# A change to a kernel

A Trainium2 kernel in raw Bass. Each change is traced through the code before it is run; then its result is given, and at the end why.

## The inputs

From the reference program:

~~~python
kernel_name = 'mk_prb_d1_jaxref_r8_3d9be5'
~~~

The reference program's inputs, by name, type and shape:

~~~text
L0_attn_x: float32 [16, 256, 128]
L0_attn_Wq: float32 [8, 8]
L0_attn_Wk: float32 [8, 8]
L0_attn_Wv: float32 [8, 8]
L0_ffn_gate_w: float32 [128, 16]
L0_ffn_gate_b: float32 [16]
L0_ffn_w1: float32 [16, 128, 176]
L0_ffn_b1: float32 [16, 176]
L0_ffn_w3: float32 [16, 128, 176]
L0_ffn_b3: float32 [16, 176]
L0_ffn_w2: float32 [16, 176, 128]
L0_ffn_b2: float32 [16, 128]
L0_ffn_sw1: float32 [128, 352]
L0_ffn_sb1: float32 [352]
L0_ffn_sw3: float32 [128, 352]
L0_ffn_sb3: float32 [352]
L0_ffn_sw2: float32 [352, 128]
L0_ffn_sb2: float32 [128]
~~~

## The kernel

This version passes the check below. Lines that stand in the diff are not repeated here, as marked.

~~~python
import concourse.bass as bass
from concourse import mybir
from contextlib import ExitStack
ALU = mybir.AluOpType
ACT = mybir.ActivationFunctionType
AX = mybir.AxisListType
F32 = mybir.dt.float32
BF16 = mybir.dt.bfloat16
I32 = mybir.dt.int32
U32 = mybir.dt.uint32
P = 128
C, T = 16, 256
N = C * T
NT = N // P
GT = 4
NG = NT // GT
GW = GT * P
H, D = 16, 8
NE, F = 16, 176
FH = F // 2
F2 = 2 * F
# ... lines 22 to 39 stand in the diff
class Chain:
    def __init__(self, eng, sem):
        self.eng, self.sem, self.base, self.n = eng, sem, 0, 0
    def did(self, ins):
        ins.then_inc(self.sem, 1)
        self.n += 1
    def sync(self, ins=None):
        if ins is not None:
            self.did(ins)
        self.eng.wait_ge(self.sem, self.base + self.n)
    def turn(self, start, it, per):
        self.base, self.n = start + it * per, 0
    def after(self, total):
        self.base, self.n = 0, total
def build(nc, d):
    ctx = ExitStack()
    with ctx:
        def sb(name, shape, dt=F32):
            return ctx.enter_context(nc.sbuf_tensor(name, shape, dt))
        def sem(name):
            return ctx.enter_context(nc.semaphore(name))
        xslot = nc.dram_tensor("xslot", (NS * P, ROW), F32).ap()
        ydram = nc.dram_tensor("ydram", (NY, P), F32).ap()
        bdram = nc.dram_tensor("bdram", (3, NBIAS), BF16).ap()
        kc = sb("kc", [P, KW])
        ubf = sb("ubf", [P, P], BF16)
        obf = sb("obf", [P, P], BF16)
# ... lines 67 to 74 stand in the diff
        rstd = sb("rstd", [P, NT])
        xsum = sb("xsum", [P, C])
        wqk = sb("wqk", [P, 3, P])
        wbd = sb("wbd", [P, 3, P])
# ... lines 79 to 85 stand in the diff
        sbc = sb("sbc", [P, NB, 2])
        fw = sb("fw", [P, NS * ROW])
        fill = fw[:, :].rearrange("p (s r) -> p s r", r=ROW)
        w13 = fw[:, 0:NE * F2]
        w2 = fw[0:FH, NE * F2:NE * (F2 + 2 * P)]
        braw = sb("braw", [P, NBIAS // P])
        bres = sb("bres", [P, NBIAS // P])
        bprt = sb("bprt", [P, 3, NBIAS // P], BF16)
        bsp = sb("bsp", [3, NBIAS], BF16)
        Vb = sb("Vb", [P, C, P])
        lg = sb("lg", [P, NT, NE])
# ... lines 97 to 103 stand in the diff
        m2 = sb("m2", [P, NT, NE])
        mbf = sb("mbf", [P, NT, NE], BF16)
        tj = sb("tj", [P, NE, NT])
        gj = sb("gj", [P, NE, NT])
        one = sb("one", [P, NE * NT])
        slot = sb("slot", [P, NT, NE])
        sm = sb("sm", [P, 8, NT])
        se = sb("se", [P, 8, NE])
        ntl = sb("ntl", [P, NE], I32)
        idx = sb("idx", [P, 2, NT], I32)
        ecmp = sb("ecmp", [1, NS, NE])
        emf = sb("emf", [1, NS])
        emi = sb("emi", [1, NS], I32)
# ... lines 117 to 130 stand in the diff
        MX, MX2, R1, R2, SUM, CW1, CW2 = range(7)
        NEX, TLF, PIN, BAS, OFF = range(5)
        ident = kc[:, K_ID:K_ID + P]
        rev_b = kc[:, K_REV:K_REV + NE].rearrange("p (a e) -> p a e", a=1).to_broadcast([P, NT, NE])
        def over_e(col):
            return col.rearrange("p (t a) -> p t a", a=1).to_broadcast([P, NT, NE])
        l_x = [sem(f"l_x{g}") for g in range(NG)]
        x_in = sem("x_in")
        l_kc, l_ws, l_sh, l_w13, l_w2, l_b = (sem(n) for n in ("l_kc", "l_ws", "l_sh", "l_w13", "l_w2", "l_b"))
# ... lines 140 to 180 stand in the diff
            return not fixed or 0 <= j < NS
# ... lines 182 to 187 stand in the diff
                if g == 0:
# ... lines 189 to 196 stand in the diff
            sp.dma_start(sw2[0:96, 2, :], d["sw2"][256:SF, :]).then_inc(l_sh, 16)
            sp.dma_start(sbc[:, 0:2, :], d["sb_a"]).then_inc(l_sh, 16)
            sp.dma_start(sbc[0:96, 2:3, :], d["sb_b"]).then_inc(l_sh, 16)
            for g in range(NG):
                sp.wait_ge(l_x[g], 16)
                sp.sem_inc(x_in, 1)
# ... lines 203 to 215 stand in the diff
                    sp.wait_ge(r_meta, j - UN + 1)
                sp.dma_start(RX[:, u, :], xs_v[j]).then_inc(d_rx[u], 16)
            for u in range(UN):
                load(u, u, None)
            with sp.Fori(0, NS // UN - 1) as it:
                for u in range(UN):
# ... lines 222 to 241 stand in the diff
            def gate():
                pool.sem_inc(p_gate, 1)
            pool.memset(one[:], 1.0)
            ch.did(pool.memset(fw[:, :], 0.0))
            pool.wait_ge(l_kc, 16)
            ch.sync()
            ch.did(pool.tensor_copy(fill[:, :, P:P + 1].bitcast(I32),
                                    kc[:, K_PAD:K_PAD + NS].bitcast(I32).rearrange("p (s a) -> p s a", a=1)))
            ch.did(pool.tensor_copy(XR[:, :, P:P + 1].bitcast(I32),
                                    kc[:, K_TOK:K_TOK + NT].bitcast(I32).rearrange("p (s a) -> p s a", a=1)))
# ... lines 252 to 275 stand in the diff
                    turn = (j + 1) // UN if fixed else None
                    pool.wait_ge(d_rx[v], 16 * (turn + 1) if fixed else j_turn(j, u, 1) * 16 + 16)
                    pool.wait_ge(d_y[v], 16 * turn if fixed else j_turn(j, u, 1) * 16)
                    gate()
                    pool.tensor_copy(meta[:, v, :], RX[:, v, P:ROW]).then_inc(r_meta, 1)
                if has(j - 3, fixed):
                    v = (u - 3) % UN
                    pool.wait_ge(r_y, j - 2)
                    pool.wait_ge(r_meta, j - 2)
                    gate()
# ... lines 286 to 299 stand in the diff
            with dve.Fori(0, NG) as g:
                dve.wait_ge(x_in, g + 1)
# ... lines 302 to 311 stand in the diff
            ch.did(dve.tensor_tensor(mean, me, mo, ALU.add))
            ch.sync(dve.tensor_tensor(var, ve, vo, ALU.add))
            ch.did(dve.tensor_tensor(dm, dm, dm, ALU.mult))
# ... lines 315 to 351 stand in the diff
            dve.tensor_tensor(lg[:], psL, gb[:].rearrange("p (a e) -> p a e", a=1).to_broadcast([P, NT, NE]),
                              ALU.add).then_inc(s_lg, 1)
            mxa = se[:, 6:8, :].rearrange("p a e -> p (a e)")
            ch.did(dve.tensor_reduce(mxa, psS.rearrange("p c r -> p r c"), AX.X, ALU.max))
            dve.wait_ge(s_lg, 1)
            ch.sync(dve.tensor_reduce(sm[:, MX, :], lg[:], AX.X, ALU.max))
            dve.tensor_tensor(ex[:], lg[:], over_e(sm[:, MX, :]), ALU.subtract).then_inc(s_dl, 1)
            dve.tensor_tensor(sd[:], psS, mxa.rearrange("p (a r) -> p a r", a=1).to_broadcast([P, C, 2 * H]),
                              ALU.subtract).then_inc(s_ds, 1)
            def pick(logits, mx, r, m):
                ch.sync(dve.tensor_tensor(eq[:], logits[:], over_e(sm[:, mx, :]), ALU.is_equal))
                ch.sync(dve.tensor_tensor(eq[:], eq[:], rev_b, ALU.mult))
                ch.sync(dve.tensor_reduce(sm[:, r, :], eq[:], AX.X, ALU.max))
                ch.sync(dve.tensor_tensor(m[:], over_e(sm[:, r, :]), rev_b, ALU.is_equal))
            pick(lg, MX, R1, m1)
            ch.sync(dve.scalar_tensor_tensor(out=lg2[:].rearrange("p t e -> p (t e)"), in0=m1[:].rearrange("p t e -> p (t e)"),
                                             scalar=-BIG, in1=lg[:].rearrange("p t e -> p (t e)"), op0=ALU.mult, op1=ALU.add))
            ch.sync(dve.tensor_reduce(sm[:, MX2, :], lg2[:], AX.X, ALU.max))
            pick(lg2, MX2, R2, m2)
            dve.tensor_tensor(mbf[:], m1[:], m2[:], ALU.add).then_inc(s_m, 1)
            dve.wait_ge(s_exg, 1)
            ch.did(dve.tensor_reduce(sm[:, SUM, :], ex[:], AX.X, ALU.add))
            ch.sync(dve.tensor_tensor(eq[:], ex[:], m2[:], ALU.mult))
            ch.did(dve.tensor_reduce(sm[:, CW2, :], eq[:], AX.X, ALU.add))
# ... lines 376 to 381 stand in the diff
            ch.did(dve.tensor_tensor_scan(gjf, one[:], tjf, 0.0, ALU.mult, ALU.add))
            ch.sync(dve.tensor_reduce(se[:, NEX, :], tj[:], AX.X, ALU.add))
            ch.did(dve.tensor_tensor(gj[:], gj[:], tj[:], ALU.subtract))
            ch.sync(dve.tensor_scalar(ntl[:], se[:, NEX, :], 127.0, None, ALU.add))
            ch.sync(dve.tensor_scalar(ntl[:], ntl[:], 7, None, ALU.arith_shift_right))
            ch.sync(dve.tensor_copy(se[:, TLF, :], ntl[:]))
            ch.sync(dve.tensor_tensor_scan(se[:, PIN, :], one[:, 0:NE], se[:, TLF, :], 0.0, ALU.mult, ALU.add))
            ch.sync(dve.tensor_tensor(se[:, BAS, :], se[:, PIN, :], se[:, TLF, :], ALU.subtract))
            ch.sync(dve.scalar_tensor_tensor(out=se[:, OFF, :], in0=se[:, BAS, :], scalar=float(P),
                                             in1=gj[:, :, 0], op0=ALU.mult, op1=ALU.subtract))
            ch.sync(dve.tensor_tensor(slot[:], gj[:].rearrange("p e t -> p t e"),
                                      se[:, OFF:OFF + 1, :].to_broadcast([P, NT, NE]), ALU.add))
            ch.sync(dve.tensor_tensor(slot[:], slot[:], PS[:, 6, :].rearrange("p (t e) -> p t e", e=NE), ALU.add))
            ch.did(dve.tensor_tensor(eq[:], slot[:], m1[:], ALU.mult))
            ch.sync(dve.tensor_tensor(lg2[:], slot[:], m2[:], ALU.mult))
            ch.did(dve.tensor_reduce(sm[:, R1, :], eq[:], AX.X, ALU.add))
            ch.sync(dve.tensor_reduce(sm[:, R2, :], lg2[:], AX.X, ALU.add))
            dve.tensor_copy(idx[:, 0, :], sm[:, R1, :]).then_inc(s_idx, 1)
            dve.tensor_copy(idx[:, 1, :], sm[:, R2, :]).then_inc(s_idx, 1)
            ch.sync(dve.tensor_tensor(
                ecmp[:], kc[0:1, K_TILE:K_TILE + NS].rearrange("p (s a) -> p s a", a=1).to_broadcast([1, NS, NE]),
# ... lines 403 to 414 stand in the diff
                    dve.tensor_tensor(sS[0:m, b, c, :], sS[0:m, b, c, :], sG[0:m, b, c, :], ALU.mult).then_inc(s_sm, 1)
            def add_z(g, b):
# ... lines 417 to 452 stand in the diff
                if has(j - 0, fixed):
                    b = u % 2
                    dve.wait_ge(r_sg, j + 1)
                    dve.wait_ge(r_at, max(j - 1, 0) if fixed else j - 1)
                    dve.tensor_tensor(ra[:, b, :], sg[:, b, :], PS[:, 2 + b, F:F2], ALU.mult).then_inc(r_a, 1)
                if has(j - 2, fixed):
                    b, v = u % 2, (u - 2) % UN
                    dve.wait_ge(r_dn, j - 1)
                    dve.wait_ge(r_meta, j - 1)
                    if not fixed:
                        dve.wait_ge(d_y[v], j_turn(j, u, -2) * 16)
                    elif j - 2 >= UN:
# ... lines 465 to 503 stand in the diff
            act.activation(pr[:].rearrange("p c r -> p (c r)"), sd[:].rearrange("p c r -> p (c r)"), ACT.Exp,
                           scale=float(P) ** -0.5).then_inc(s_exa, 1)
            for q, bank in enumerate((6, 7, 4, 5)):
                act.wait_ge(s_v, q + 1)
                act.activation(Vb[:, GT * q:GT * q + GT, :].rearrange("p c e -> p (c e)"), PS[:, bank, :],
                               ACT.Copy).then_inc(s_vb, 1)
            def gates(g, b, first):
                for c, (_, m) in enumerate(SCH):
                    k = c % 2 if b == 0 else (c + 1) % 2
                    act.wait_ge(s_up, g * NB + c + 1)
                    if not first:
                        act.wait_ge(s_z, g - 1)
                    act.activation(sS[0:m, b, c, :], PS[0:m, k, :], ACT.Silu, bias=sbc[0:m, c, 0:1]).then_inc(s_sg, 1)
                    act.activation(sG[0:m, b, c, :], PS[0:m, 2 + k, :], ACT.Identity, bias=sbc[0:m, c, 1:2]).then_inc(s_sg, 1)
            act.wait_ge(l_sh, 96)
            gates(0, 0, True)
            gates(1, 1, True)
            with act.Fori(1, NG // 2) as it:
                for b in range(2):
                    gates(it * 2 + b, b, False)
            def run(j, u, fixed):
                if has(j + 1, fixed):
                    b = (u + 1) % 2
                    act.wait_ge(r_tp, j + 2)
                    act.wait_ge(r_up, max(j, 0) if fixed else j)
                    act.activation(rxT[:, b, :], PS[:, b, 0:P], ACT.Copy).then_inc(r_xt, 1)
                if has(j, fixed):
                    b = u % 2
                    act.wait_ge(r_up, j + 1)
                    act.wait_ge(r_a, max(j - 1, 0) if fixed else j - 1)
                    act.activation(sg[:, b, :], PS[:, 2 + b, 0:F], ACT.Silu).then_inc(r_sg, 1)
                if has(j - 1, fixed):
                    b = (u - 1) % 2
                    act.wait_ge(r_at, j)
# ... lines 538 to 585 stand in the diff
                    pe.wait_ge(s_lg, 1)
                    pe.wait_ge(s_ds, 1)
                pe.matmul(PS[:, bank, :], kc[:, K_ONE:K_ONE + P], Qv[:, GT * q:GT * q + GT, :].rearrange("p c e -> p (c e)"),
                          start=True, stop=True).then_inc(s_v, 1)
            def up(g, b, first):
                for c, (f, m) in enumerate(SCH):
                    k = c % 2 if b == 0 else (c + 1) % 2
                    n = g * NB + c
                    if not (first and b == 0 and c < 2):
                        pe.wait_ge(s_sg, 2 * n - 2)
                    xv = xnT[:, bass.ds(g * GW, GW)]
                    pe.matmul(PS[0:m, k, :], sw1[:, f:f + m], xv, start=True, stop=True)
                    pe.matmul(PS[0:m, 2 + k, :], sw3[:, f:f + m], xv, start=True, stop=True).then_inc(s_up, 1)
            def down(g, b, first):
                pe.wait_ge(s_sm, g * NB + NB)
# ... lines 601 to 611 stand in the diff
            pe.wait_ge(k_bf, 1)
            pe.wait_ge(s_m, 1)
            pe.wait_ge(s_vb, C // GT)
# ... lines 615 to 620 stand in the diff
                for b in range(2):
                    up(it * 2 + b, b, False)
                for b in range(2):
# ... lines 624 to 637 stand in the diff
                    pe.wait_ge(d_rx[v], 16 * ((j + 1) // UN + 1) if fixed else j_turn(j, u, 1) * 16 + 16)
                    pe.wait_ge(r_xt, max(j, 0) if fixed else j)
# ... lines 640 to 651 stand in the diff
                    pe.wait_ge(r_att, max(j - 2, 0) if fixed else j - 2)
                    pe.transpose(PS[0:FH, 4 + b, 0:P], ra[:, b, 0:FH], ident)
# ... lines 654 to 660 stand in the diff
                    for k in range(2):
# ... lines 662 to 667 stand in the diff
    k = np.zeros((P, KW), np.float32)
    i, j = np.arange(P)[:, None], np.arange(P)[None, :]
    k[:, K_ID:K_ID + P] = i == j
    k[:, K_BLK:K_BLK + P] = i // D == j // D
    k[:, K_U:K_U + P] = i < j
    k[:, K_ONE:K_ONE + P] = 1
    k[:, K_BO:K_BO + H] = i // D == np.arange(H)[None, :]
# ... lines 675 to 681 stand in the diff
def arrays_of(inp):
    import numpy as np
    a = {n: np.asarray(v) for n, v in inp.items()}
    f = "L0_ffn_"
    w13 = np.concatenate([a[f + "w1"], a[f + "w3"]], axis=2)
    b13 = np.concatenate([a[f + "b1"], a[f + "b3"]], axis=1)
    r = {
        "x": a["L0_attn_x"].reshape(N, P),
        "kc": constants(),
# ... lines 691 to 698 stand in the diff
        "w13": w13.transpose(1, 0, 2).reshape(P, NE * F2),
        "w2": a[f + "w2"].reshape(NE, 2, FH, P).transpose(2, 0, 1, 3).reshape(FH, NE * 2 * P),
    }
    return {n: np.ascontiguousarray(v) for n, v in r.items()}
def program(nc, arrays):
    d = {n: nc.dram_tensor(f"in_{n}", v.shape, mybir.dt.from_np(v.dtype), kind="ExternalInput").ap()
         for n, v in arrays.items()}
    d["out"] = nc.dram_tensor("out_0", (N, P), F32, kind="ExternalOutput").ap()
    build(nc, d)
def kernel(**inputs):
    import concourse.bacc as bacc
    from concourse.bass_utils import run_bass_kernel_spmd
    arrays = arrays_of(inputs)
    nc = bacc.Bacc("TRN2", target_bir_lowering=False, num_devices=1)
    program(nc, arrays)
    r = run_bass_kernel_spmd(nc, [{f"in_{n}": v for n, v in arrays.items()}], core_ids=[0])
    return r.results[0]["out_0"].reshape(C, T, P)
~~~

## The check

Each version is built for the chip and then run in the instruction-level simulator with its race detector on. The run must end, and the outputs must be finite and agree with the reference within bounds. A version can fail by a data race, a semaphore race, a deadlock, NaN or inf, wrong values, a read of memory that it has not written, or a refusal by the build. The simulator fills memory that was never written with NaN and refuses most reads of bytes that still belong to an earlier tile.

## Change 1, to the kernel above

~~~diff
--- before.py
+++ after.py
@@ -22,18 +22,21 @@
 SF = 352
 SCH = [(0, 128), (128, 128), (256, 96)]
 NB = len(SCH)
+CT = C // (NG // 2)
 NS = 80
 UN = 8
 ROW = P + 2
+YL = 4
 EPS = 1e-5
 BIG = 3.0e38
-NBIAS = NE * (F2 + P)
+NBIAS = NE * (F2 + P) + P
 K_ID, K_BLK, K_U, K_ONE = 0, 128, 256, 384
 K_BO = 512
 K_REV = K_BO + H
 K_TILE = K_REV + NE
 K_TOK = K_TILE + NS
-K_PAD = K_TOK + NT
+K_TOK2 = K_TOK + NT
+K_PAD = K_TOK2 + NT
 K_EPS = K_PAD + NS
 KW = K_EPS + 2
 NY = 2 * N + NS * P
@@ -67,8 +70,6 @@
         X = sb("X", [P, NT, P])
         XR = sb("XR", [P, NT, ROW])
         xnT = sb("xnT", [P, N])
-        xns = sb("xns", [P, 2, GT, P])
-        xTs = sb("xTs", [P, 2, GW])
         prod = sb("prod", [P, 2, GW])
         st = sb("st", [P, NT, 6])
         mv = sb("mv", [P, 3, NT])
@@ -79,7 +80,6 @@
         mbd = sb("mbd", [P, P])
         gw = sb("gw", [P, NE])
         gb = sb("gb", [P, NE])
-        sb2 = sb("sb2", [P, P])
         sw1 = sb("sw1", [P, SF])
         sw3 = sb("sw3", [P, SF])
         sw2 = sb("sw2", [P, NB, P])
@@ -97,7 +97,8 @@
         ex = sb("ex", [P, NT, NE])
         sd = sb("sd", [P, C, 2 * H])
         pr = sb("pr", [P, C, 2 * H])
-        at = sb("at", [P, 2, 2, P])
+        at = sb("at", [P, CT, 2, P])
+        alt = sb("alt", [P, NT, 2])
         eq = sb("eq", [P, NT, NE])
         lg2 = sb("lg2", [P, NT, NE])
         m1 = sb("m1", [P, NT, NE])
@@ -117,14 +118,14 @@
         sS = sb("sS", [P, 2, NB, GW])
         sG = sb("sG", [P, 2, NB, GW])
         Qv = sG[:].rearrange("p b c w -> p (b c w)")[:, 0:C * P].rearrange("p (c e) -> p c e", c=C)
-        yl = sS[:].rearrange("p b c w -> p (b c w)")[:, 0:4 * GW].rearrange("p (b k w) -> p b k w", b=2, k=2)
-        ob = sS[:].rearrange("p b c w -> p (b c w)")[:, 4 * GW:6 * GW].rearrange("p (b w) -> p b w", b=2)
+        yl = XR[:].rearrange("p t r -> p (t r)")[:, 0:YL * 2 * GW].rearrange("p (b t k e) -> p b t k e", b=YL, k=2, e=P)
+        ob = sS[:].rearrange("p b c w -> p (b c w)")[:, 0:YL * GW].rearrange("p (b w) -> p b w", b=YL)
         RX = sb("RX", [P, UN, ROW])
         meta = sb("meta", [P, UN, 2])
-        xTs_w = xTs[:].rearrange("p b w -> p (b w)")
-        rxT = xTs_w[:, 0:2 * P].rearrange("p (b w) -> p b w", b=2)
-        sg = xTs_w[:, 2 * P:2 * P + 2 * F].rearrange("p (b w) -> p b w", b=2)
-        ra = xTs_w[:, 2 * P + 2 * F:2 * P + 4 * F].rearrange("p (b w) -> p b w", b=2)
+        prod_w = prod[:].rearrange("p b w -> p (b w)")
+        rxT = prod_w[:, 0:2 * P].rearrange("p (b w) -> p b w", b=2)
+        sg = prod_w[:, 2 * P:2 * P + 2 * F].rearrange("p (b w) -> p b w", b=2)
+        ra = prod_w[:, 2 * P + 2 * F:2 * P + 4 * F].rearrange("p (b w) -> p b w", b=2)
         raT = sb("raT", [FH, 2, 2 * P])
         yb = sb("yb", [P, UN, P])
         PS = ctx.enter_context(nc.psum_tensor("PS", [P, 8, 512], F32))
@@ -140,41 +141,38 @@
         cd, ca, cp = sem("cd"), sem("ca"), sem("cp")
         k_bf, k_wbd, k_mbd, k_bprt = sem("k_bf"), sem("k_wbd"), sem("k_mbd"), sem("k_bprt")
         d_bst, d_bld, d_fill = sem("d_bst"), sem("d_bld"), sem("d_fill")
-        s_var, s_std, s_xn, s_xr, s_tp, s_xt, s_xc = (sem(n) for n in ("s_var", "s_std", "s_xn", "s_xr", "s_tp", "s_xt", "s_xc"))
+        s_st, s_var, s_std, s_xn, s_tp, s_xt = (sem(n) for n in ("s_st", "s_var", "s_std", "s_xn", "s_tp", "s_xt"))
         s_y, s_pr, s_sc = sem("s_y"), sem("s_pr"), sem("s_sc")
         s_lg, s_dl, s_ds, s_exg, s_exa, s_q, s_v, s_vb = (sem(n) for n in ("s_lg", "s_dl", "s_ds", "s_exg", "s_exa", "s_q", "s_v", "s_vb"))
         s_m, s_rk, s_em, s_idx, s_cw = (sem(n) for n in ("s_m", "s_rk", "s_em", "s_idx", "s_cw"))
         s_up, s_sg, s_sm, s_z, s_za = (sem(n) for n in ("s_up", "s_sg", "s_sm", "s_z", "s_za"))
-        s_at, s_ax, s_x2 = sem("s_at"), sem("s_ax"), sem("s_x2")
-        d_sc = [sem("d_sc0"), sem("d_sc1")]
+        s_at, s_ax = sem("s_at"), sem("s_ax")
+        d_sc = [[sem(f"d_sc{k}{h}") for h in range(2)] for k in range(2)]
         d_rx = [sem(f"d_rx{u}") for u in range(UN)]
         d_y = [sem(f"d_y{u}") for u in range(UN)]
         r_meta, r_tp, r_xt, r_up, r_sg, r_a, r_at, r_att, r_dn, r_y = (
             sem(n) for n in ("r_meta", "r_tp", "r_xt", "r_up", "r_sg", "r_a", "r_at", "r_att", "r_dn", "r_y"))
-        d_yl = [sem("d_yl0"), sem("d_yl1")]
-        d_o = [sem("d_o0"), sem("d_o1")]
+        d_yl = [sem(f"d_yl{b}") for b in range(YL)]
+        d_o = [sem(f"d_o{b}") for b in range(YL)]
         p_gate = sem("p_gate")
         s_f1, s_f2 = sem("s_f1"), sem("s_f2")
         x_v = d["x"].rearrange("(t p) e -> p t e", p=P)
         out_v = d["out"].rearrange("(t p) e -> p t e", p=P)
-        y_v = ydram[0:2 * N, :].rearrange("(k t p) e -> k p t e", k=2, p=P)
+        y_v = ydram[0:2 * N, :].rearrange("(p t k) e -> p t k e", t=NT, k=2)
         xs_v = xslot.rearrange("(s p) r -> s p r", p=P)
         def j_turn(j, u, ahead):
             return loop_it[0] + (u + ahead) // UN
         loop_it = [None]
-        def steps(eng, run, chain=None, per=0):
+        def steps(eng, run, top=None):
             turns = (NS - 4) // UN
             for j in range(-1, 3 + UN):
                 run(j, j, True)
-            start = chain.n if chain else 0
             with eng.Fori(1, turns) as it:
                 loop_it[0] = it
-                if chain:
-                    chain.turn(start, it, per)
+                if top:
+                    top(it)
                 for u in range(3, 3 + UN):
                     run(it * UN + u, u, False)
-            if chain:
-                chain.after(start + turns * per)
             for j in range(3 + turns * UN, NS + 4):
                 run(j, j, True)
         def has(j, fixed):
@@ -182,6 +180,7 @@
         block = ctx.enter_context(nc.Block())
         @block.sync
         def _(sp):
+            sp.dma_start(braw[:], d["biases"]).then_inc(l_b, 16)
             sp.dma_start(kc[:], d["kc"]).then_inc(l_kc, 16)
             for g in range(NG):
                 sp.dma_start(X[:, g * GT:(g + 1) * GT, :], x_v[:, g * GT:(g + 1) * GT, :]).then_inc(l_x[g], 16)
@@ -189,8 +188,6 @@
                     sp.dma_start(wqk[:].rearrange("p a b -> p (a b)"), d["wqk"]).then_inc(l_ws, 16)
                     sp.dma_start(gw[:], d["gate_w"]).then_inc(l_ws, 16)
                     sp.dma_start(gb[:], d["gate_b"].to_broadcast([P, NE])).then_inc(l_ws, 16)
-                    sp.dma_start(sb2[:], d["sb2"].to_broadcast([P, P])).then_inc(l_ws, 16)
-                    sp.dma_start(braw[:], d["biases"]).then_inc(l_b, 16)
             sp.dma_start(sw1[:], d["sw1"]).then_inc(l_sh, 16)
             sp.dma_start(sw3[:], d["sw3"]).then_inc(l_sh, 16)
             sp.dma_start(sw2[:, 0:2, :], d["sw2"][0:256, :].rearrange("(c p) n -> p c n", p=P)).then_inc(l_sh, 16)
@@ -203,13 +200,9 @@
             sp.wait_ge(d_fill, 16)
             sp.dma_start(w13, d["w13"]).then_inc(l_w13, 16)
             sp.dma_start(w2, d["w2"]).then_inc(l_w2, 16)
-            sp.wait_ge(k_bprt, 1)
-            for k in range(3):
-                sp.dma_start(bdram[k].rearrange("(p w) -> p w", p=P), bprt[:, k, :]).then_inc(d_bst, 16)
-            sp.wait_ge(d_bst, 48)
-            sp.dma_start(bsp[:], bdram).then_inc(d_bld, 16)
-            sp.wait_ge(d_sc[0], 16 * NT)
-            sp.wait_ge(d_sc[1], 16 * NT)
+            for k in range(2):
+                for h in range(2):
+                    sp.wait_ge(d_sc[k][h], 16 * (NT // 2))
             def load(j, u, turn):
                 if turn is not None:
                     sp.wait_ge(r_tp, j - UN + 1)
@@ -222,20 +215,16 @@
                     load((it + 1) * UN + u, u, it)
             for u in range(UN):
                 sp.wait_ge(d_y[u], 16 * (NS // UN))
-            def fetch(g, b, first):
-                if not first:
-                    sp.wait_ge(s_f2, g - 1)
-                sp.dma_start(yl[:, b, 0, :].rearrange("p (t e) -> p t e", t=GT),
-                             y_v[0][:, bass.ds(g * GT, GT), :]).then_inc(d_yl[b], 16)
-                sp.dma_start(yl[:, b, 1, :].rearrange("p (t e) -> p t e", t=GT),
-                             y_v[1][:, bass.ds(g * GT, GT), :]).then_inc(d_yl[b], 16)
-            fetch(0, 0, True)
-            fetch(1, 1, True)
-            with sp.Fori(0, NG // 2 - 1) as it:
-                for b in range(2):
-                    fetch(it * 2 + 2 + b, b, False)
-            for b in range(2):
-                sp.wait_ge(d_o[b], 16 * (NG // 2))
+            def fetch(g, b):
+                sp.dma_start(yl[:, b], y_v[:, bass.ds(g * GT, GT), :, :]).then_inc(d_yl[b], 16)
+            for b in range(YL):
+                fetch(b, b)
+            with sp.Fori(0, NG // YL - 1) as it:
+                for b in range(YL):
+                    sp.wait_ge(s_f2, it * YL + b + 1)
+                    fetch(it * YL + YL + b, b)
+            for b in range(YL):
+                sp.wait_ge(d_o[b], 16 * (NG // YL))
         @block.gpsimd
         def _(pool):
             ch = Chain(pool, cp)
@@ -252,24 +241,24 @@
             ch.sync()
             pool.dma_start(xslot.rearrange("(p s) r -> p (s r)", p=P),
                            fw[:, :]).then_inc(d_fill, 16)
-            with pool.Fori(0, NG // 2) as it:
-                for b in range(2):
-                    g = it * 2 + b
-                    pool.wait_ge(s_xn, g + 1)
-                    pool.tensor_copy(XR[:, bass.ds(g * GT, GT), 0:P], xns[:, b]).then_inc(s_xr, 1)
-                    pool.wait_ge(s_xt, 2 * g + 2)
-                    pool.tensor_copy(xnT[:, bass.ds(g * GW, GW)], xTs[:, b]).then_inc(s_xc, 1)
+            ch.did(pool.tensor_copy(alt[:, :, 0:1].bitcast(I32),
+                                    kc[:, K_TOK2:K_TOK2 + NT].bitcast(I32).rearrange("p (s a) -> p s a", a=1)))
+            pool.wait_ge(s_xt, 2 * NG)
+            pool.wait_ge(k_wbd, 1)
             pool.tensor_tensor(Qv, xsum[:].rearrange("p (c a) -> p c a", a=1).to_broadcast([P, C, P]),
                                wbd[:, 2:3, :].to_broadcast([P, C, P]), ALU.mult).then_inc(s_q, 1)
-            pool.tensor_tensor(X[:], X[:], sb2[:].rearrange("p (a e) -> p a e", a=1).to_broadcast([P, NT, P]),
-                               ALU.add).then_inc(s_x2, 1)
             pool.wait_ge(d_fill, 16)
             pool.wait_ge(s_idx, 2)
+            pool.wait_ge(s_cw, 2)
             for k in range(2):
-                pool.wait_ge(s_cw, k + 1)
-                for t in range(NT):
-                    pool.indirect_dma_start(xslot, bass.IndirectOffsetOnAxis(ap=idx[:, k, t:t + 1], axis=0),
-                                            XR[:, t, :], None).then_inc(d_sc[k], 16)
+                for h in range(2):
+                    half = slice(h * NT // 2, (h + 1) * NT // 2)
+                    if k == 1:
+                        pool.wait_ge(d_sc[0][h], 16 * (NT // 2))
+                        ch.sync(pool.tensor_copy(XR[:, half, P:ROW], alt[:, half, :]))
+                    for t in range(half.start, half.stop):
+                        pool.indirect_dma_start(xslot, bass.IndirectOffsetOnAxis(ap=idx[:, k, t:t + 1], axis=0),
+                                                XR[:, t, :], None).then_inc(d_sc[k][h], 16)
             def run(j, u, fixed):
                 if has(j + 1, fixed):
                     v = (u + 1) % UN
@@ -286,14 +275,15 @@
                     pool.indirect_dma_start(ydram, bass.IndirectOffsetOnAxis(ap=meta[:, v, 0:1].bitcast(I32), axis=0),
                                             yb[:, v, :], None).then_inc(d_y[v], 16)
             steps(pool, run)
-            with pool.Fori(0, NG // 2) as it:
-                for b in range(2):
-                    g = it * 2 + b
-                    pool.wait_ge(d_yl[b], it * 32 + 32)
-                    pool.tensor_tensor(yl[:, b, 0, :], yl[:, b, 0, :], yl[:, b, 1, :], ALU.add).then_inc(s_f1, 1)
         @block.vector
         def _(dve):
             ch = Chain(dve, cd)
+            dve.wait_ge(l_b, 16)
+            ch.sync(dve.tensor_copy(bprt[:, 0, :], braw[:]))
+            ch.sync(dve.tensor_tensor(bres[:], braw[:], bprt[:, 0, :], ALU.subtract))
+            ch.sync(dve.tensor_copy(bprt[:, 1, :], bres[:]))
+            ch.sync(dve.tensor_tensor(bres[:], bres[:], bprt[:, 1, :], ALU.subtract))
+            dve.tensor_copy(bprt[:, 2, :], bres[:]).then_inc(k_bprt, 1)
             dve.wait_ge(l_kc, 16)
             dve.tensor_copy(ubf[:], kc[:, K_U:K_U + P])
             dve.tensor_copy(obf[:], kc[:, K_ONE:K_ONE + P]).then_inc(k_bf, 1)
@@ -302,10 +292,8 @@
                 for t in range(GT):
                     ins = dve.bn_stats(st[:, bass.ds(g * GT + t, 1), :].rearrange("p a s -> p (a s)"),
                                        X[:, bass.ds(g * GT + t, 1), :].rearrange("p a s -> p (a s)"))
-                ch.turn(0, g, 1)
-                ch.did(ins)
-            ch.after(NG)
-            ch.sync()
+                ins.then_inc(s_st, 1)
+            dve.wait_ge(s_st, NG)
             me, mo, ve, vo = (st[:, :, k] for k in (1, 4, 2, 5))
             mean, var, dm = mv[:, 0, :], mv[:, 1, :], mv[:, 2, :]
             ch.did(dve.tensor_tensor(dm, me, mo, ALU.subtract))
@@ -315,37 +303,26 @@
             ch.did(dve.tensor_scalar(mean, mean, 0.5, None, ALU.mult))
             ch.sync(dve.tensor_scalar(var, var, 1.0 / P, None, ALU.mult))
             dve.scalar_tensor_tensor(out=var, in0=dm, scalar=0.25, in1=var, op0=ALU.mult, op1=ALU.add).then_inc(s_var, 1)
-            dve.wait_ge(l_ws, 64)
+            dve.wait_ge(l_ws, 48)
             dve.tensor_tensor(wbd[:], wqk[:], kc[:, K_BLK:K_BLK + P].rearrange("p (a b) -> p a b", a=1)
                               .to_broadcast([P, 3, P]), ALU.mult).then_inc(k_wbd, 1)
             dve.wait_ge(s_std, 1)
             ch.sync(dve.reciprocal(rstd[:], rstd[:]))
-            def norm(g, b, first):
-                if not first:
-                    dve.wait_ge(s_tp, g - 1)
-                    dve.wait_ge(s_xr, g - 1)
-                for t in range(GT):
-                    ins = dve.tensor_scalar(
-                        xns[:, b, t, :], X[:, bass.ds(g * GT + t, 1), :].rearrange("p a s -> p (a s)"),
-                        mv[:, 0, bass.ds(g * GT + t, 1)],
-                        rstd[:, bass.ds(g * GT + t, 1)], ALU.subtract, ALU.mult)
+            def norm(g):
+                for t in range(g * GT, (g + 1) * GT):
+                    ins = dve.tensor_scalar(XR[:, t, 0:P], X[:, t, :], mean[:, t:t + 1], rstd[:, t:t + 1],
+                                            ALU.subtract, ALU.mult)
                 ins.then_inc(s_xn, 1)
-            def products(g, b, first):
+            norm(0)
+            norm(1)
+            for g in range(NG):
+                if g + 2 < NG:
+                    norm(g + 2)
                 dve.wait_ge(s_y, g + 1)
-                if not first:
+                if g >= 2:
                     dve.wait_ge(s_sc, g - 1)
-                dve.tensor_tensor(prod[:, b, :], PS[:, 2 + b, :], xTs[:, b, :], ALU.mult).then_inc(s_pr, 1)
-            norm(0, 0, True)
-            norm(1, 1, True)
-            for b in range(2):
-                norm(2 + b, b, False)
-                products(b, b, True)
-            with dve.Fori(1, NG // 2 - 1) as it:
-                for b in range(2):
-                    norm(it * 2 + 2 + b, b, False)
-                    products(it * 2 + b, b, False)
-            for b in range(2):
-                products(NG - 2 + b, b, False)
+                dve.tensor_tensor(prod[:, g % 2, :], PS[:, 2 + g % 2, :], xnT[:, g * GW:(g + 1) * GW],
+                                  ALU.mult).then_inc(s_pr, 1)
             dve.wait_ge(s_sc, NG)
             psL = PS[:, 4, :].rearrange("p (t e) -> p t e", e=NE)
             psS = PS[:, 5, :].rearrange("p (c r) -> p c r", c=C)
@@ -376,6 +353,8 @@
             ch.sync(dve.reciprocal(sm[:, CW1, :], sm[:, SUM, :]))
             ch.did(dve.tensor_tensor(sm[:, CW2, :], sm[:, CW2, :], sm[:, CW1, :], ALU.mult))
             dve.tensor_copy(XR[:, :, P + 1:P + 2], sm[:, CW1, :].rearrange("p (t a) -> p t a", a=1)).then_inc(s_cw, 1)
+            ch.sync()
+            dve.tensor_copy(alt[:, :, 1:2], sm[:, CW2, :].rearrange("p (t a) -> p t a", a=1)).then_inc(s_cw, 1)
             dve.wait_ge(s_rk, 1)
             ch.sync(dve.tensor_copy(tj[:], PS[:, 7, :].rearrange("p (t e) -> p e t", e=NE)))
             tjf, gjf = tj[:].rearrange("p e t -> p (e t)"), gj[:].rearrange("p e t -> p (e t)")
@@ -403,12 +382,6 @@
                 se[0:1, PIN:PIN + 1, :].to_broadcast([1, NS, NE]), ALU.is_ge))
             ch.sync(dve.tensor_reduce(emf[:], ecmp[:], AX.X, ALU.add))
             dve.tensor_scalar(emi[:], emf[:], float(NE - 1), None, ALU.min).then_inc(s_em, 1)
-            dve.wait_ge(l_b, 16)
-            ch.sync(dve.tensor_copy(bprt[:, 0, :], braw[:]))
-            ch.sync(dve.tensor_tensor(bres[:], braw[:], bprt[:, 0, :], ALU.subtract))
-            ch.sync(dve.tensor_copy(bprt[:, 1, :], bres[:]))
-            ch.sync(dve.tensor_tensor(bres[:], bres[:], bprt[:, 1, :], ALU.subtract))
-            dve.tensor_copy(bprt[:, 2, :], bres[:]).then_inc(k_bprt, 1)
             def gated(g, b):
                 for c, (_, m) in enumerate(SCH):
                     dve.wait_ge(s_sg, 2 * (g * NB + c) + 2)
@@ -417,36 +390,34 @@
                 dve.wait_ge(s_z, g + 1)
                 v = X[:, bass.ds(g * GT, GT), :].rearrange("p t e -> p (t e)")
                 dve.tensor_tensor(v, PS[:, 4 + b, :], v, ALU.add).then_inc(s_za, 1)
+            def attend(part):
+                for k in range(CT):
+                    c = part * CT + k
+                    prv = pr[:, bass.ds(c, 1), :].rearrange("p a (b h) -> p (a b) h", b=2).rearrange(
+                        "p b (h a) -> p b h a", a=1).to_broadcast([P, 2, H, D])
+                    vbv = Vb[:, bass.ds(c, 1), :].rearrange("p a (h e) -> p a h e", h=H).to_broadcast([P, 2, H, D])
+                    ins = dve.tensor_tensor(at[:, k].rearrange("p b (h e) -> p b h e", h=H), prv, vbv, ALU.mult)
+                ins.then_inc(s_at, 1)
+                dve.wait_ge(s_at, part + 1)
+                xv = X[:, bass.ds(part * CT * 2, CT * 2), :].rearrange("p t e -> p (t e)")
+                dve.tensor_tensor(xv, xv, at[:].rearrange("p k b e -> p (k b e)"), ALU.add).then_inc(s_ax, 1)
             gated(0, 0)
             gated(1, 1)
-            dve.wait_ge(s_x2, 1)
-            add_z(0, 0)
-            add_z(1, 1)
-            dve.wait_ge(d_sc[0], 16 * NT)
-            rowno = XR[:, :, P:P + 1].bitcast(I32)
-            ch.did(dve.tensor_scalar(rowno, rowno, N, None, ALU.add))
-            dve.wait_ge(cd, ch.n)
-            dve.tensor_copy(XR[:, :, P + 1:P + 2], sm[:, CW2, :].rearrange("p (t a) -> p t a", a=1)).then_inc(s_cw, 1)
             dve.wait_ge(s_exa, 1)
-            asum = se[:, 4:6, :].rearrange("p a e -> p (a e)")
+            asum = se[:, 6:8, :].rearrange("p a e -> p (a e)")
             ch.sync(dve.tensor_reduce(asum, pr[:].rearrange("p c r -> p r c"), AX.X, ALU.add))
             ch.sync(dve.reciprocal(asum, asum))
             ch.sync(dve.tensor_tensor(pr[:], pr[:], asum.rearrange("p (a r) -> p a r", a=1).to_broadcast([P, C, 2 * H]), ALU.mult))
             dve.wait_ge(s_vb, C // GT)
-            dve.wait_ge(s_za, 2)
-            start = ch.n
-            with dve.Fori(0, C) as c:
-                ch.turn(start, c, 2)
-                prv = pr[:, bass.ds(c, 1), :].rearrange("p a (b h) -> p (a b) h", b=2).rearrange(
-                    "p b (h a) -> p b h a", a=1).to_broadcast([P, 2, H, D])
-                vbv = Vb[:, bass.ds(c, 1), :].rearrange("p a (h e) -> p a h e", h=H).to_broadcast([P, 2, H, D])
-                ch.sync(dve.tensor_tensor(at[:, 0].rearrange("p b (h e) -> p b h e", h=H), prv, vbv, ALU.mult))
-                xv = X[:, bass.ds(c * 2, 2), :]
-                ch.sync(dve.tensor_tensor(xv, xv, at[:, 0], ALU.add))
-            ch.after(start + 2 * C)
+            attend(0)
+            dve.wait_ge(s_ax, 1)
+            add_z(0, 0)
+            add_z(1, 1)
             with dve.Fori(1, NG // 2) as it:
                 for b in range(2):
                     gated(it * 2 + b, b)
+                attend(it)
+                dve.wait_ge(s_ax, it + 1)
                 for b in range(2):
                     add_z(it * 2 + b, b)
             def run(j, u, fixed):
@@ -465,39 +436,37 @@
                         dve.wait_ge(d_y[v], 16 * ((j - 2) // UN))
                     dve.tensor_scalar(yb[:, v, :], PS[:, 6 + b, 0:P], meta[:, v, 1:2], None, ALU.mult).then_inc(r_y, 1)
             steps(dve, run)
-            def close(it, first):
-                for b in range(2):
-                    g = it * 2 + b
-                    dve.wait_ge(s_f1, g + 1)
-                    if not first:
-                        dve.wait_ge(d_o[b], it * 16)
-                    dve.tensor_tensor(ob[:, b, :], yl[:, b, 0, :],
-                                      X[:, bass.ds(g * GT, GT), :].rearrange("p t e -> p (t e)"), ALU.add).then_inc(s_f2, 1)
-            close(0, True)
-            with dve.Fori(1, NG // 2) as it:
-                close(it, False)
+            def close(g, b, it, first):
+                dve.wait_ge(d_yl[b], it * 16 + 16)
+                if not first:
+                    dve.wait_ge(d_o[b], it * 16)
+                o = ob[:, b].rearrange("p (t e) -> p t e", t=GT)
+                dve.tensor_tensor(o, yl[:, b, :, 0, :], X[:, bass.ds(g * GT, GT), :], ALU.add).then_inc(s_f1, 1)
+                dve.wait_ge(s_f1, g + 1)
+                dve.tensor_tensor(o, o, yl[:, b, :, 1, :], ALU.add).then_inc(s_f2, 1)
+            for b in range(YL):
+                close(b, b, 0, True)
+            with dve.Fori(1, NG // YL) as it:
+                for b in range(YL):
+                    close(it * YL + b, b, it, False)
         @block.scalar
         def _(act):
+            act.wait_ge(k_bprt, 1)
+            for k in range(3):
+                act.dma_start(bdram[k].rearrange("(p w) -> p w", p=P), bprt[:, k, :]).then_inc(d_bst, 16)
+            act.wait_ge(d_bst, 48)
+            act.dma_start(bsp[:], bdram).then_inc(d_bld, 16)
             act.wait_ge(s_var, 1)
             act.wait_ge(l_kc, 16)
             act.activation(rstd[:], mv[:, 1, :], ACT.Sqrt,
                            bias=kc[:, K_EPS:K_EPS + 1]).then_inc(s_std, 1)
             act.wait_ge(k_mbd, 1)
             act.activation(mbd[:], PS[:, 6, 0:P], ACT.Copy).then_inc(k_mbd, 1)
-            def out_xt(g, b, first):
+            for g in range(NG):
                 act.wait_ge(s_tp, g + 1)
-                if not first:
-                    act.wait_ge(s_y, g - 1)
-                    act.wait_ge(s_pr, g - 1)
-                    act.wait_ge(s_xc, g - 1)
                 for k in range(2):
-                    act.activation(xTs[:, b, k * T:(k + 1) * T], PS[:, b, k * T:(k + 1) * T], ACT.Copy,
-                                   accum_out=xsum[:, bass.ds(g * 2 + k, 1)]).then_inc(s_xt, 1)
-            out_xt(0, 0, True)
-            out_xt(1, 1, True)
-            with act.Fori(1, NG // 2) as it:
-                for b in range(2):
-                    out_xt(it * 2 + b, b, False)
+                    act.activation(xnT[:, g * GW + k * T:g * GW + (k + 1) * T], PS[:, g % 2, k * T:(k + 1) * T],
+                                   ACT.Copy, accum_out=xsum[:, 2 * g + k:2 * g + k + 1]).then_inc(s_xt, 1)
             act.wait_ge(s_dl, 1)
             act.activation(ex[:].rearrange("p t e -> p (t e)"), ex[:].rearrange("p t e -> p (t e)"), ACT.Exp).then_inc(s_exg, 1)
             act.wait_ge(s_ds, 1)
@@ -538,48 +507,46 @@
                     act.wait_ge(r_dn, max(j - 2, 0) if fixed else j - 2)
                     act.activation(raT[:, b, :], PS[0:FH, 4 + b, 0:2 * P], ACT.Copy).then_inc(r_att, 1)
             steps(act, run)
-            with act.Fori(0, NG // 2) as it:
-                for b in range(2):
-                    g = it * 2 + b
+            with act.Fori(0, NG // YL) as it:
+                for b in range(YL):
+                    g = it * YL + b
                     act.wait_ge(s_f2, g + 1)
                     act.dma_start(out_v[:, bass.ds(g * GT, GT), :], ob[:, b, :].rearrange("p (t e) -> p t e", t=GT)).then_inc(d_o[b], 16)
         @block.tensor
         def _(pe):
             pe.wait_ge(k_wbd, 1)
             pe.matmul(PS[:, 6, 0:P], wbd[:, 0, :], wbd[:, 1, :], start=True, stop=True).then_inc(k_mbd, 1)
-            pe.wait_ge(l_ws, 64)
+            pe.wait_ge(l_ws, 48)
             pe.wait_ge(k_mbd, 2)
-            def turn(g, b, first):
+            def turn(g):
                 pe.wait_ge(s_xn, g + 1)
-                if not first:
+                if g >= 2:
                     pe.wait_ge(s_xt, 2 * g - 2)
                 for t in range(GT):
-                    ins = pe.transpose(PS[:, b, t * P:(t + 1) * P], xns[:, b, t, :], ident)
+                    ins = pe.transpose(PS[:, g % 2, t * P:(t + 1) * P], XR[:, g * GT + t, 0:P], ident)
                 ins.then_inc(s_tp, 1)
-            def project(g, b, first):
+            def project(g):
                 pe.wait_ge(s_xt, 2 * g + 2)
-                if not first:
+                if g >= 2:
                     pe.wait_ge(s_pr, g - 1)
-                for t in range(GT):
-                    pe.matmul(PS[:, 4, bass.ds((g * GT + t) * NE, NE)], xTs[:, b, t * P:(t + 1) * P], gw[:],
-                              start=True, stop=True)
-                pe.matmul(PS[:, 2 + b, :], mbd[:], xTs[:, b, :], start=True, stop=True).then_inc(s_y, 1)
-            def scores(g, b):
+                pe.matmul(PS[:, 2 + g % 2, :], mbd[:], xnT[:, g * GW:(g + 1) * GW], start=True, stop=True).then_inc(s_y, 1)
+                for t in range(g * GT, (g + 1) * GT):
+                    pe.matmul(PS[:, 4, t * NE:(t + 1) * NE], xnT[:, t * P:(t + 1) * P], gw[:], start=True, stop=True)
+            def scores(g):
                 pe.wait_ge(s_pr, g + 1)
                 for t in range(GT):
-                    ins = pe.matmul(PS[:, 5, bass.ds((g * GT + t) * H, H)], prod[:, b, t * P:(t + 1) * P],
+                    ins = pe.matmul(PS[:, 5, (g * GT + t) * H:(g * GT + t + 1) * H], prod[:, g % 2, t * P:(t + 1) * P],
                                     kc[:, K_BO:K_BO + H], start=True, stop=True)
                 ins.then_inc(s_sc, 1)
-            def groups(it, first):
-                for b in range(2):
-                    turn(it * 2 + b, b, first)
-                for b in range(2):
-                    project(it * 2 + b, b, first)
-                for b in range(2):
-                    scores(it * 2 + b, b)
-            groups(0, True)
-            with pe.Fori(1, NG // 2) as it:
-                groups(it, False)
+            turn(0)
+            turn(1)
+            for g in range(NG):
+                project(g)
+                if g + 2 < NG:
+                    turn(g + 2)
+                if g >= 1:
+                    scores(g - 1)
+            scores(NG - 1)
             pe.wait_ge(s_q, 1)
             for q, bank in enumerate((6, 7, 4, 5)):
                 if bank == 4:
@@ -601,11 +568,11 @@
                 if not first:
                     pe.wait_ge(s_za, g - 1)
                 for t in range(GT):
+                    zt = PS[:, 4 + b, t * P:(t + 1) * P]
+                    pe.matmul(zt, obf[0:3, :], bsp[:, NBIAS - P:NBIAS], start=True, stop=False)
                     for c, (_, m) in enumerate(SCH):
-                        ins = pe.matmul(PS[:, 4 + b, t * P:(t + 1) * P], sS[0:m, b, c, t * P:(t + 1) * P],
-                                        sw2[0:m, c, :], start=(c == 0), stop=(c == NB - 1))
+                        ins = pe.matmul(zt, sS[0:m, b, c, t * P:(t + 1) * P], sw2[0:m, c, :], start=False, stop=(c == NB - 1))
                 ins.then_inc(s_z, 1)
-            pe.wait_ge(s_xc, NG)
             pe.wait_ge(l_sh, 96)
             up(0, 0, True)
             up(1, 1, True)
@@ -615,6 +582,7 @@
             mk = mbf[:].rearrange("p t e -> p (t e)")
             pe.matmul(PS[:, 6, :], ubf[:], mk, start=True, stop=True)
             pe.matmul(PS[:, 7, :], obf[:], mk, start=True, stop=True).then_inc(s_rk, 1)
+            pe.wait_ge(d_bld, 16)
             down(0, 0, True)
             down(1, 1, True)
             with pe.Fori(1, NG // 2) as it:
@@ -624,14 +592,15 @@
                     down(it * 2 + b, b, False)
             pe.wait_ge(l_w13, 16)
             pe.wait_ge(l_w2, 16)
-            pe.wait_ge(d_bld, 16)
             pe.wait_ge(s_em, 1)
             pe.wait_ge(s_sg, 2 * NG * NB)
             pe.wait_ge(s_za, NG)
-            def expert(j):
-                if isinstance(j, int):
-                    return pe.value_load(emi[0:1, j:j + 1], min_val=0, max_val=NE - 1)
-                return pe.value_load(emi[0:1, bass.ds(j, 1)], min_val=0, max_val=NE - 1)
+            held = [pe.alloc_register(f"expert{v}") for v in range(UN)]
+            def read_expert(j, u):
+                at = slice(j, j + 1) if isinstance(j, int) else bass.ds(j, 1)
+                pe.reg_load(held[u % UN], emi[0:1, at])
+            def expert(u):
+                return pe.snap(held[u % UN], min_val=0, max_val=NE - 1)
             def run(j, u, fixed):
                 if has(j + 1, fixed):
                     b, v = (u + 1) % 2, (u + 1) % UN
@@ -640,12 +609,14 @@
                     pe.transpose(PS[:, b, 0:P], RX[:, v, 0:P], ident).then_inc(r_tp, 1)
                 if has(j, fixed):
                     b = u % 2
-                    e = expert(j)
+                    e = expert(u)
                     pe.wait_ge(r_xt, j + 1)
                     pe.wait_ge(r_a, max(j - 1, 0) if fixed else j - 1)
                     pe.matmul(PS[:, 2 + b, 0:F2], obf[0:3, :], bsp[:, bass.ds(e * F2, F2)], start=True, stop=False)
                     pe.matmul(PS[:, 2 + b, 0:F2], rxT[:, b, :], w13[:, bass.ds(e * F2, F2)], start=False,
                               stop=True).then_inc(r_up, 1)
+                    if has(j + 1, fixed):
+                        read_expert(j + 1, u + 1)
                 if has(j - 1, fixed):
                     b = (u - 1) % 2
                     pe.wait_ge(r_a, j)
@@ -654,7 +625,7 @@
                     pe.transpose(PS[0:FH, 4 + b, P:2 * P], ra[:, b, FH:F], ident).then_inc(r_at, 1)
                 if has(j - 2, fixed):
                     b = u % 2
-                    e = expert(j - 2)
+                    e = expert(u - 2)
                     pe.wait_ge(r_att, j - 1)
                     pe.wait_ge(r_y, max(j - 3, 0) if fixed else j - 3)
                     pe.matmul(PS[:, 6 + b, 0:P], obf[0:3, :], bsp[:, bass.ds(e * P + NE * F2, P)], start=True, stop=False)
@@ -662,6 +633,7 @@
                         ins = pe.matmul(PS[:, 6 + b, 0:P], raT[:, b, k * P:(k + 1) * P],
                                         w2[:, bass.ds(e * 2 * P + k * P, P)], start=False, stop=(k == 1))
                     ins.then_inc(r_dn, 1)
+            read_expert(0, 0)
             steps(pe, run)
 def constants():
     import numpy as np
@@ -675,7 +647,8 @@
     k[:, K_REV:K_REV + NE] = NE - np.arange(NE)
     k[:, K_TILE:K_TILE + NS] = np.arange(NS)
     kb = k.view(np.int32)
-    kb[:, K_TOK:K_TOK + NT] = i + P * np.arange(NT)[None, :]
+    kb[:, K_TOK:K_TOK + NT] = (i * NT + np.arange(NT)[None, :]) * 2
+    kb[:, K_TOK2:K_TOK2 + NT] = kb[:, K_TOK:K_TOK + NT] + 1
     kb[:, K_PAD:K_PAD + NS] = 2 * N + i * NS + np.arange(NS)[None, :]
     k[:, K_EPS] = EPS
     return k
@@ -691,8 +664,7 @@
         "wqk": np.concatenate([np.tile(a["L0_attn_Wq"], (H, H)), np.tile(a["L0_attn_Wk"], (H, H)),
                                np.tile(a["L0_attn_Wv"].T, (H, H))], axis=1),
         "gate_w": a[f + "gate_w"], "gate_b": a[f + "gate_b"].reshape(1, NE),
-        "sb2": a[f + "sb2"].reshape(1, P),
-        "biases": np.concatenate([b13.reshape(-1), a[f + "b2"].reshape(-1)]).reshape(P, NBIAS // P),
+        "biases": np.concatenate([b13.reshape(-1), a[f + "b2"].reshape(-1), a[f + "sb2"]]).reshape(P, NBIAS // P),
         "sw1": a[f + "sw1"], "sw3": a[f + "sw3"], "sw2": a[f + "sw2"],
         "sb_a": np.stack([a[f + "sb1"][:256].reshape(2, P).T, a[f + "sb3"][:256].reshape(2, P).T], axis=2),
         "sb_b": np.stack([a[f + "sb1"][256:], a[f + "sb3"][256:]], axis=1)[:, None, :],
~~~

### Trace

1. The diff, in order.
- Constants: `CT` = 4, `YL` = 4, `NBIAS` = 7680 + 128 = 7808, new `K_TOK2`.
- `xns`, `xTs`, `sb2` go; `at` grows to [P,4,2,P]; `alt` is new.
- `yl` moves onto `XR`, `ob` stays on `sS` with four slots; `rxT`, `sg`, `ra` move onto `prod`.
- Semaphores: `s_st`, four `d_sc`, four `d_yl`, four `d_o`; `s_xr`, `s_xc`, `s_x2` go.
- SP: `braw` loads first, `l_ws` ends at 48, the bias round trip moves to ACT, `fetch` has four slots.
- Pool: `alt` copy, new waits before `Qv`, scatter in halves, final add removed.
- DVE: bias split first, `norm` writes `XR`, `products` reads `xnT`, `attend`, new `close`.
- ACT: writes `xnT` directly.
- PE: `turn`/`project`/`scores` unrolled, `s_y` now comes before the gate matmuls, bias matmul in `down`, expert index held in registers.
- Host: new row numbers, `sb2` joins `biases`.

2. Shapes. 7808/128 = 61 columns for `braw`. `yl` takes 4·2·512 = 4096 of 32·130 = 4160 floats of `XR`, so t = 4. `ob` takes 2048 of 3072. `prod_w` needs 256 + 704 = 960 of 1024. Space: `at` +3 KiB, `alt` +256 B, `bsp` +256 B, against 8.5 KiB removed; the total shrinks.

3. Bank 4 logits. Does DVE read `psL` before the gate matmuls end? DVE waits `s_sc >= NG`, raised by the last matmul of `scores(7)`, issued after `project(7)`. The Trainium skill, "PSUM — Partial Sum Buffer", states that matmuls start and complete in program order, so the gate matmuls are done. Each gate matmul has `start=True, stop=True` on its own columns, so cleared bits lose no data.

4. Front pipeline. `turn(g)` writes bank g%2 after `s_xt >= 2g-2`: for g = 2 that is 2, both copies of group 0; for g = 7 it is 12, group 5. `project(g)` waits `s_xt >= 2g+2` and `s_pr >= g-1`. DVE's product g waits `s_y >= g+1`, which follows PE's wait on `s_xt`, so its `xnT` read is ordered. `s_sc >= g-1` at g = 2 needs `scores(0)`, issued in PE trip 1 after `project(1)` and `turn(3)`; `turn(3)` needs `s_xn >= 4`, given by `norm(3)` in DVE trip 1, before product 1. No cycle forms. PE's `up` reads `xnT` after `project(7)` waited `s_xt >= 16`, which replaces `s_xc`.

5. `XR` data. DVE `norm` writes columns 0:128, Pool writes column 128, DVE writes column 129. The scatter waits `s_idx >= 2` and `s_cw >= 2`. The `norm` writes reach DVE's later work through `s_xn`, `s_tp`, `s_xt`, `s_y`, so they precede both increments.

6. `alt`. Pool writes `alt[:, :, 0:1]` with `ch.did`, which makes `ch.n` one higher, and no `ch.sync()` follows it. The Pool lines after it are `wait_ge(s_xt, 16)`, `wait_ge(k_wbd, 1)`, the `Qv` product, waits on `d_fill`, `s_idx`, `s_cw`, the k = 0 scatters, `wait_ge(d_sc[0][0], 256)` and then
`ch.sync(pool.tensor_copy(XR[:, half, P:ROW], alt[:, half, :]))`.
`Chain.sync` issues the instruction first and waits on `cp` afterwards. So this copy reads column 0 of `alt` before Pool has ever waited on the `cp` increment of the writer.

7. Does another chain order that write before the read? One candidate is `s_q`, raised by the later Pool `Qv` product: PE waits `s_q`, raises `s_v`, ACT raises `s_vb`, PE waits `s_vb >= 4` and raises `s_rk`, DVE waits `s_rk`, then raises `s_idx`, and Pool waits `s_idx >= 2`. So the completion of `Qv` precedes the copy. Does the completion of `Qv` imply the earlier `alt` write finished? The Trainium skill, "GPSIMD Engine Reference", says consecutive Pool instructions are no barrier between cores, each core serving its own 16 partitions in turn, and that completion needs all eight cores with writes landed. The "PSUM — Partial Sum Buffer" page calls the GpSimd queue strict FIFO. All eight cores finished `Qv`, each after its share of the `alt` copy, and the read touches the same partitions as the write. The chain closes the suspicion. Column 1 comes from DVE under `s_cw >= 2`. The overwrite of `XR` columns 128:130 waits for all 16 scatters of that half (256).

8. `X`. `attend(0)` updates tiles 0..7 after `norm` long finished; `add_z(0)`, `add_z(1)` (tiles 0..7) follow `s_ax >= 1`. Trip `it` updates tiles 8it..8it+7, and `add_z(2it+b)` follows `s_ax >= it+1`. Channel c maps to tiles 2c, 2c+1, matching `at` order (k, b). `at` is rewritten in the next trip after `s_ax >= it+1`. `asum` now overwrites `se[:, 6:8]`; its last reader raised `s_ds`, and DVE waits `s_exa`, which follows it.

9. `down`. Bias matmul with `start=True` on `zt`, then three accumulations, one t at a time; the next t's start clears bits of a finished group only. `bsp` is guarded by `d_bld >= 16`. bf16 K = 3 then fp32 in one group has the same form as `PS[:, 2 + b, 0:F2]` in `run`, each matmul having matching operand dtypes. ACT's DMAs: `k_bprt`, three stores, `d_bst >= 48`, load. `k_bprt` comes at DVE's start, so `s_std` is only delayed.

10. `prod` aliases. ACT writes `rxT` after `r_tp`, which PE raises after `scores(7)`. `sg` and `ra` follow `r_up` likewise; DVE's last `prod` write precedes `s_pr`.

11. Registers. Step j reads `held[u%8]`, then loads `held[(u+1)%8]` for j+1, then reads `held[(u-2)%8]`, loaded at step j−3 and not reloaded until j+5. In the loop u runs 3..10 with j = 8·it + u, so u%8 = j%8. `turns` = 9; the loop ends at j = 74, loading `emi[75]`; fixed steps stop loading at j = 79. `read_expert(0, 0)` follows `s_em >= 1`. Each use goes through a fresh `snap`.

12. Rows. Token (p, t), choice k, goes to row (p·32 + t)·2 + k, which is `"(p t k)"` in `y_v`. All 8192 rows are written once. Pad rows stay at 2N and above.

13. Tail. `fetch` overwrites `XR` after SP waited all `d_sc` and all `d_y` at 160. Fetch 4+b waits `s_f2 >= b+1`. `close` waits `d_yl[b]` 16 then 32, and `d_o[b] >= 16` before reusing `ob`; `s_f1 >= g+1` orders the two adds. `ob` over `sS` follows PE's last `down` through `s_z`. `X` in `close` follows `s_za` through PE's wait and `r_dn`. SP ends on `d_o[b] >= 32`, two stores each.

14. No fault is certain. The riskiest new access is Pool's read of `alt[:, half, :]` with no wait on its own `cp` increment, closed only by `pool.wait_ge(s_idx, 2)` through the `s_q` chain; next comes the register reload. The forecast is a pass, with a data race as the main alternative.

Verdict before the run: it passes the check (chance of passing: 62 in 100).

### Result

The version passed the check.

## Why change 1 passed

A near version failed with a data race:

~~~text
RaceCondition: Single-core race (core 0)
WRITE(sS) without proper synchronization with prior op READ(sS) that updates d_o0 to 16, but this WRITE only waited on d_o0 >= 0. The prior op is SDMA packets on HWDGE queue of Activation (qActDynamicHW) engines 0,1,2,3,4,5,6,7,8,9,10,11,12,13,14,15 (#4 on engine 0).
[cut]
~~~

From that version to this one:

~~~diff
--- before.py
+++ after.py
@@ -437,7 +437,7 @@
                     dve.tensor_scalar(yb[:, v, :], PS[:, 6 + b, 0:P], meta[:, v, 1:2], None, ALU.mult).then_inc(r_y, 1)
             steps(dve, run)
-            def close(g, b, it):
+            def close(g, b, it, first):
                 dve.wait_ge(d_yl[b], it * 16 + 16)
-                if not isinstance(it, int):
+                if not first:
                     dve.wait_ge(d_o[b], it * 16)
                 o = ob[:, b].rearrange("p (t e) -> p t e", t=GT)
@@ -446,8 +446,8 @@
                 dve.tensor_tensor(o, o, yl[:, b, :, 1, :], ALU.add).then_inc(s_f2, 1)
             for b in range(YL):
-                close(b, b, 0)
+                close(b, b, 0, True)
             with dve.Fori(1, NG // YL) as it:
                 for b in range(YL):
-                    close(it * YL + b, b, it)
+                    close(it * YL + b, b, it, False)
         @block.scalar
         def _(act):
~~~

The tightest place is the reuse of `ob`, a view of `sS`. It has `YL` = 4 slots for `NG` = 8 groups, so each slot is filled twice. ACT's store of group b reads `ob[:, b, :]` and raises `d_o[b]` by 16. DVE's `close` for group 4+b overwrites that slot.

The wait `d_yl[b] >= 32` does not order these two. It follows `s_f2 >= b+1`, the same increment that only starts the store. The line that orders them is `dve.wait_ge(d_o[b], it * 16)`, which is 16 at `it` = 1.

The rule comes from the Trainium skill, "DMA: Bandwidth & Descriptors": once a DMA's full completion count has arrived, its data has landed, and an intermediate count does not show that.

The near version guarded that wait with `if not isinstance(it, int)`. Its message names a `WRITE(sS)` that "only waited on d_o0 >= 0" against an Activation-queue read that "updates d_o0 to 16". The writer is likely the first add of `close` for group 4. `dve.Fori(1, NG // YL)` has one trip, 1 to 2, which is likely why `it` counts as an int there. The guard is all that differs between the two versions, and the message shows that the wait was never emitted. The explicit `first` flag, `False` in the loop, emits it whatever the type of `it`. Neither version was run on a chip.

The trace in hindsight. Step 13 decided it: "`d_o[b] >= 16` before reusing `ob`" is the wait whose absence failed the near version. Step 14 did not list it among the riskiest accesses.

Step 2 is false in "`at` +3 KiB": `at` grows from 2·2·128·4 = 2048 to 4·2·128·4 = 4096 bytes, +2 KiB. The total still shrinks.

Step 9 closed the mixed bf16 and fp32 group on its likeness to `run`. Step 11 took the behaviour of `reg_load` and `snap` on trust. The result settles these two, and the `alt` read of steps 6 and 7, for the simulator only; on a chip they are not run.

To carry over. When a change deepens an output ring and so shortens a `Fori` to one trip, check that the wait on the store's completion semaphore before a slot is reused is still emitted. A guard on the Python type of the loop index can drop it, so pass an explicit flag.
